# A change to a kernel

A Trainium2 kernel in raw Bass. Each change is traced through the code before it is run; then its result is given, and at the end why.

## The inputs

From the reference program:

~~~python
kernel_name = 'mk_gnn_resnorm_d2_gnn_r32_cf1a9b'
~~~

The reference program's inputs, by name, type and shape:

~~~text
x: float32 [3125, 128]
src: int32 [100000]
dst: int32 [100000]
L0_gnn_W_l0: float32 [128, 128]
L0_gnn_b_l0: float32 [128]
L0_gnn_W_r0: float32 [128, 128]
L0_gnn_W_l1: float32 [128, 128]
L0_gnn_b_l1: float32 [128]
L0_gnn_W_r1: float32 [128, 128]
L1_gnn_W_in: float32 [128, 256]
L1_gnn_b_in: float32 [256]
L1_gnn_router_W: float32 [3, 512, 8]
L1_gnn_router_b: float32 [3, 8]
L1_gnn_weak_W: float32 [3, 4, 256, 256]
L1_gnn_weak_b: float32 [3, 4, 256]
L1_gnn_strong_W1: float32 [3, 4, 256, 512]
L1_gnn_strong_b1: float32 [3, 4, 512]
L1_gnn_strong_W2: float32 [3, 4, 512, 256]
L1_gnn_strong_b2: float32 [3, 4, 256]
L1_gnn_conf_W: float32 [3, 256, 1]
L1_gnn_conf_b: float32 [3, 1]
L1_gnn_W_out: float32 [256, 128]
L1_gnn_b_out: float32 [128]
~~~

## The kernel

This version passes the check below. Parts that the changes do not touch are left out, as marked.

~~~python
from contextlib import ExitStack
import concourse.bass as bass
from concourse import mybir
from concourse.alu_op_type import AluOpType as ALU
ACT = mybir.ActivationFunctionType
F32 = mybir.dt.float32
F32R = mybir.dt.float32r
BF16 = mybir.dt.bfloat16
I32 = mybir.dt.int32
U32 = mybir.dt.uint32
EPE = mybir.EngineType.PE
EDVE = mybir.EngineType.DVE
EPOOL = mybir.EngineType.Pool
EACT = mybir.EngineType.Activation
P = 128
N = 3125
E = 100000
S = 25
CE = 125
C = E // CE
CP = 100
CJ = C // CP
W = 4
NW = S * P // W
WC = W * S
T = C + NW
G = 8
B16 = 16
RS = 8
GA = 4 * WC
PAD = 512 - GA
NOH = 4
NST = 2
EC = (NST + 1) * WC
FAR = 384
TP = 400
ABSENT_DST = 8000
# ... lines 38 to 44 left out
H = 256
# ... lines 46 to 60 left out
XW = 264
# ... lines 62 to 70 left out
def build(nc, x, src, dst, Wl0, bl0, Wr0, Wl1, bl1, Wr1, W_in, b_in, router_W, router_b, weak_W, weak_b,
          strong_W1, strong_b1, strong_W2, strong_b2, conf_W, conf_b, W_out, b_out, out):
    with ExitStack() as ctx:
# ... lines 74 to 79 left out
        psum = ctx.enter_context(nc.psum_tensor("psum", [P, 8, 512], F32))
# ... lines 81 to 89 left out
        arena = sb("arena", [P, 103900], BF16)
        used = [0, P]
        def carve(shape, dt, rows=P):
            n = 1
            for k in shape:
                n *= k
            cols = n * (1 if dt == BF16 else 2)
            a = arena[0:rows, used[0]:used[0] + cols]
            used[0] += cols
            assert used[0] <= 103900, used[0]
            a = a if dt == BF16 else a.bitcast(dt)
            names = "abcd"[:len(shape)]
            if len(shape) > 1:
                a = a.rearrange(f"p ({' '.join(names)}) -> p {' '.join(names)}", **dict(zip(names[1:], shape[1:])))
            return a
        adj = carve([NW * WC], BF16)
        build_from = used[0]
        zeros_b = carve([P], BF16)
        iota2 = carve([P, 2], BF16)
        lo_of = carve([T], BF16, CE)
        lead_of = carve([T // G * NST], BF16, CE)
        loc_of = carve([T // G * (G - NST)], BF16, CE)
        iota_e = carve([EC, 2], BF16)
        w_off = carve([T // G], I32, 1)
        w_rel = carve([T // G * (G - NST)], I32, 1)
        oh1 = carve([NOH, B16 // 2, P, 2], BF16, CE)
        wf = oh1[0:1].rearrange("p b n c z -> p (b n c z)")[:, 0:2 * T].bitcast(F32)
        first_w = carve([8, WC], BF16)
        tables_from = used[0]
        step_no = carve([T], F32)
        wdiff = carve([TP], F32, CE)
        iota_f = carve([P], F32)
        ones_b = carve([512], BF16)
        first = carve([4, CE], BF16, 1)
        last_w = carve([CJ], I32, CP)
# ... lines 125 to 130 stand in the diff
        used[0] = tables_from
        oh2 = carve([NOH, B16 // G * (G - NST) // 2, WC, 2], BF16, CE)
        ohe = carve([2, B16 // G, EC, 2], BF16, CE)
        assert tables_to <= used[0]
        EK = 2 * CJ * CE * 2
        used[0] = NW * WC - (5 * EK + 2 * CJ * TP)
        tail_from = used[0]
        edge_src = carve([2, CJ, CE], I32, CP)
# ... lines 139 to 144 stand in the diff
        used[0] = build_from
        ring = carve([NK, SK, BN], BF16)
        x_all_from = used[0]
        x_all = carve([S, D], F32)
        used[0] = x_all_from
        aggx = carve([BN], F32)
        xT = carve([BN], F32)
        st = carve([TB, 3, H], BF16)
        assert used[0] <= x_all_from + 2 * S * D
        used[0] = 0
        hs = carve([S, 3, H], BF16)
        recip = carve([S * P], F32)
        assert used[0] == S * 2 * H * 2
        halves = nc.alloc_sbuf_tensor_at("halves", [P, S, 2, H], F32R, offset=arena_at)
        weights_from = used[0]
        w1 = carve([3 * NS, 2, M], F32)
        w2 = carve([NS, FT, H], F32)
        weights_to = used[0]
        used[0] = weights_from
        w1f = carve([23 * 2 * M], F32)
        one_w = w1f[:, 20 * 2 * M:22 * 2 * M].rearrange("p (f n) -> p f n", f=FT)
        no_w = w1f[:, 22 * 2 * M:23 * 2 * M]
# ... lines 167 to 173 left out
        wl = [carve([D], F32) for _ in range(2)]
        wr = [carve([D], F32) for _ in range(2)]
        w_in = carve([H], F32)
        w_out = carve([2, D], F32)
        bl = [carve([D], F32) for _ in range(2)]
# ... lines 179 to 190 left out
        tabs = carve([6, SLOTS], I32, 1)
# ... lines 192 to 203 left out
        assert used[0] <= build_from, used[0]
        used[0] = weights_from
        h_new = nc.alloc_sbuf_tensor_at("h_new", [P, S, H], F32, offset=arena_at + 2 * used[0])
        used[0] += 2 * S * H
        assert used[0] <= weights_to
        used[0] = build_from
        ring3 = nc.alloc_sbuf_tensor_at("ring3", [P, 3, SK, BN], BF16, offset=arena_at + 2 * used[0])
        used[0] += 3 * SK * BN
        wide_b = nc.alloc_sbuf_tensor_at("wide_b", [P, SK, BN], F32R, offset=arena_at + 2 * used[0])
        assert used[0] + 2 * SK * BN == x_all_from
        wide_a = nc.alloc_sbuf_tensor_at("wide_a", [P, SK, BN], F32R, offset=arena_at + 2 * x_all_from)
        adj32 = (wide_a, wide_b)
        used[0] = build_from
# ... lines 217 to 221 left out
        assert used[0] <= x_all_from, used[0]
# ... lines 223 to 226 left out
        part_no = sb("part_no", [P, 1], F32)
# ... lines 228 to 242 left out
        zrow = sb("zrow", [P, XW], F32)
# ... lines 244 to 252 left out
        s_in = sem("edges_in"); s_const = sem("constants"); s_v = sem("vector_steps"); s_past = sem("chunks_past")
        s_gath = sem("keys_gathered"); s_tab = sem("offsets_ready"); s_lo = sem("sources_ready"); s_pad = sem("edges_padded")
        s_gread = sem("keys_read")
        s_oh1 = sem("source_one_hots"); s_oh2 = sem("window_one_hots"); s_ohe = sem("leading_one_hots"); s_step = sem("superstep_summed")
        s_stage = sem("first_window_staged"); s_wide = sem("new_windows_copied"); s_first = sem("first_window_added"); s_zero = sem("adjacency_zeroed")
# ... lines 258 to 272 left out
        s_zx = sem("sorted_rows_zeroed"); s_zrow = sem("zero_row_ready")
# ... lines 274 to 297 left out
        LJ = (CJ - 1) * CP * CE
# ... lines 299 to 320 left out
        def layout(eng, copy, ks):
            view = adj.rearrange("p (w s d) -> p s w d", s=S, d=W)
            NWB = BN // W
            def block_pieces(b, head=False):
                for k in ks:
                    if not head:
                        eng.wait_ge(s_dump[k], b * 16)
                    for s in range(SK):
                        ins = copy(ring[:, k, s].rearrange("p (w d) -> p w d", d=W),
                                   view[:, k * SK + s, bass.ds(b * NWB, NWB)])
                    ins.then_inc(s_rel[k], 1)
# ... lines 332 to 335 left out
        def _(sp):
            sp.wait_ge(s_pad, 2)
            for a, b in ((edge_src, src), (edge_dst, dst)):
                sp.dma_start(a[:, 0], b.rearrange("(j p e) -> p j e", p=CP, e=CE)).then_inc(s_in, 16)
                sp.dma_start(a[:, 1, 0:CJ - 1], b[CE:CE + LJ].rearrange("(j p e) -> p j e", p=CP, e=CE)).then_inc(s_in, 16)
                sp.dma_start(a[0:CP - 1, 1, CJ - 1], b[CE + LJ:E].rearrange("(p e) -> p e", e=CE)).then_inc(s_in, 16)
            for l in range(NL):
# ... lines 343 to 346 left out
                sp.dma_start(rbias[:, l, 0:NE], router_b[l:l + 1].broadcast_to((P, NE))).then_inc(s_wt, 16)
                sp.dma_start(rbias[:, l, NE:NE + 1], conf_b[l:l + 1].broadcast_to((P, 1))).then_inc(s_wt, 16)
# ... lines 349 to 352 left out
            sp.wait_ge(s_zrow, 1)
            for e in range(NE):
                n = CAP // P
                sp.dma_start(xs_d[e * CAP:(e + 1) * CAP].rearrange("(p r) c -> p (r c)", p=P).rearrange("p (n z) -> p n z", n=n),
                              zrow[:, :].unsqueeze(1).broadcast_to((P, n, XW))).then_inc(s_zx, 16)
            sp.dma_start(h_rows[P * S:P * S + SLOTS * M].rearrange("(p r) f -> p r f", p=P),
                         zrow[:, 0:H].unsqueeze(1).broadcast_to((P, SLOTS * M // P, H))).then_inc(s_zx, 16)
# ... lines 360 to 373 left out
            for o, i in ((bl[0], bl0), (bl[1], bl1), (b_outb, b_out), (b_inb, b_in)):
                sp.dma_start(o, i.unsqueeze(0).broadcast_to((P, i.shape[0]))).then_inc(s_wt, 16)
            def expert_weights(l):
# ... lines 377 to 381 left out
                sp.dma_start(b2[:, 0:NS], strong_b2[l:l + 1].broadcast_to((P, NS, H))).then_inc(s_wexp, 16)
# ... lines 383 to 476 left out
                for b in range(NB):
                    if p == 2 and b:
                        first_pieces(b)
                        expert_states(p, b)
                    elif p > 2:
                        for k in range(NK):
                            if b or k > 2:
                                expert_piece(p, b, k)
                        if b == 1:
                            sp.wait_ge(c_lo, len(UNITS) * (p - 2))
                            expert_weights(p - 2)
                        expert_states(p, b)
                slots_in(p)
                for u in range(len(UNITS)):
                    new_states_in(p, u)
                    if 3 <= u < 6 and p < 4:
                        expert_piece(p + 1, 0, u - 3)
            for b in range(NB):
                final_residual_in(b)
            sp.wait_ge(f_st[0], 16 * 3 + 16)
            sp.wait_ge(f_st[1], 16 * 2)
        @block.gpsimd
# ... lines 499 to 518 stand in the diff
                    w_off[0:1, bass.ds(i * RS, RS)], engines=(EPOOL,), min_val=0, max_val=(NW - G - 1) * WC,
                    skip_runtime_bounds_check_because="a window's offset")
                for u in range(RS):
                    pool.wait_ge(s_stage, i * RS + u + 1)
                    pool.wait_ge(s_wide, i * RS + u + 1)
                    pool.wait_ge(s_first, i * RS + u + 1)
                    a = adj[:, bass.ds(off[u], WC)]
                    pool.tensor_tensor(a, first_w[:, u % 8], a, ALU.add).then_inc(s_first, 1)
            with pool.Fori(0, T // G // RS) as i:
                adds(i)
            pool.memset(ones_s[:, :], 1.0).then_inc(s_prep, 1)
            pool.iota(eno[:, :], [[1, NE]], base=0, channel_multiplier=0, allow_small_or_imprecise_dtypes=True).then_inc(s_prep, 1)
            for l in range(NL):
                pool.memset(rw[:, l, 2:4, NE:NE + 1], 0.0).then_inc(s_prep, 1)
            pool.iota(cap0[:, :], [[CAP, NE]], base=0, channel_multiplier=0, allow_small_or_imprecise_dtypes=True).then_inc(s_prep, 1)
            pool.iota(nxt[:, :], [[CAP, NE]], base=0, channel_multiplier=0, allow_small_or_imprecise_dtypes=True).then_inc(s_prep, 1)
            pool.iota(slot_no[:, :], [[1, SLOTS]], base=0, channel_multiplier=0, allow_small_or_imprecise_dtypes=True).then_inc(s_prep, 1)
            pool.iota(fulls[:, :], [[M, 13]], base=0, channel_multiplier=0, allow_small_or_imprecise_dtypes=True).then_inc(s_prep, 1)
            pool.iota(row_no[:, :], [[P, 2]], base=0, channel_multiplier=1, allow_small_or_imprecise_dtypes=True).then_inc(s_prep, 1)
            pool.iota(spare[:, :, :], [[M, SLOTS], [P, 2]], base=P * S, channel_multiplier=1, allow_small_or_imprecise_dtypes=True).then_inc(s_prep, 1)
            pool.iota(goal[:, :], [[1, S]], base=0, channel_multiplier=S, allow_small_or_imprecise_dtypes=True).then_inc(s_prep, 1)
            pool.memset(sel[:, :, :], 0.0).then_inc(s_prep, 1)
            for l in range(NL):
                pool.memset(b1v[:, l, 0:NS, 2:FT], 0.0).then_inc(s_prep, 1)
            pool.wait_ge(s_first, T // G + 1)
            pool.wait_ge(s_wide, T // G + 1)
# ... lines 545 to 586 left out
                        pool.wait_ge(a_hst, 16 * NB)
                    elif j == 0:
                        pool.wait_ge(a_ldh, 16 * NB * (p - 2))
                    J = slot(p, j)
                    if J:
                        pool.wait_ge(b_sc[(J - 1) % 2], 32 * ((J - 1) // 2 + 1))
                    for h in range(2):
                        pool.wait_ge(b_yr, 2 * J + h + 1)
                        pool.indirect_dma_start(h_rows, bass.IndirectOffsetOnAxis(ap=idx[:, j % 2, h:h + 1], axis=0), ybuf[:, j % 2, h], None,
                                                compute_op=ALU.add).then_inc(b_sc[j % 2], 16)
            for b in range(NB):
                pool.wait_ge(f_done, b + 1)
                last = b == NB - 1
                n0, m = b * BN, TB - 1 if last else TB
                pool.dma_start(out[n0:n0 + m * P].rearrange("(t p) d -> p t d", p=P), rfin[b % 2][:, 0:m]).then_inc(f_st[b % 2], 16)
                if last:
                    pool.dma_start(out[(S - 1) * P:N], rfin[b % 2][0:N - (S - 1) * P, TB - 1]).then_inc(f_st[b % 2], 16)
        @block.vector
        def _(v):
            v.nop().then_inc(s_aggf, 1)
            v.nop().then_inc(s_fd, 2)
            n = [0]
            def link(ins):
# ... lines 610 to 619 stand in the diff
            link(v.tensor_scalar(key_a[:], edge_src[:], 7, 2, ALU.logical_shift_right, ALU.logical_shift_left))
            link(v.tensor_scalar(key_b[:], edge_dst[:], 3, None, ALU.bitwise_and))
            link(v.tensor_tensor(key_a[:], key_a[:], key_b[:], ALU.bitwise_or))
            link(v.tensor_tensor(delta[:, 1], key_a[:, 1], key_a[:, 0], ALU.subtract))
            link(v.tensor_copy(first[:, 1], key_a[0:1, 0, 0]))
            link(v.tensor_scalar(key_a[:], edge_dst[:], 5, 3, ALU.logical_shift_right, ALU.logical_shift_left))
            link(v.tensor_tensor(delta[:, 2], key_a[:, 1], key_a[:, 0], ALU.subtract))
            link(v.tensor_copy(first[:, 2], key_a[0:1, 0, 0]))
            link(v.tensor_scalar(key_a[:], edge_dst[:], 2, 7, ALU.logical_shift_right, ALU.bitwise_and))
            link(v.scalar_tensor_tensor(delta[:, 3], key_a[:, 1], 1.0, key_a[:, 0], ALU.add, ALU.subtract))
            link(v.tensor_copy(first[:, 3], key_a[0:1, 0, 0]))
            link(v.tensor_scalar(last_w[:, :], edge_dst[:, 0, :, CE - 1], 2, None, ALU.logical_shift_right))
            link(v.tensor_tensor(chunk_end[:, :], last_w[:, :], chunk_no[:, :], ALU.add))
            def compare(m):
                if m >= 2:
                    v.wait_ge(s_gath, m - 1)
                for j in range(CJ):
                    ins = v.tensor_scalar(past[:, m % 2, j], step_no[0:CP, m * TP:(m + 1) * TP], chunk_end[:, j:j + 1], None, ALU.is_gt)
                ins.then_inc(s_past, 1)
            link(v.memset(passed[:, 0:1], -1.0))
            compare(0)
            for m in range(T // TP):
                t0 = m * TP
                if m + 1 < T // TP:
                    compare(m + 1)
                v.wait_ge(s_gath, m + 1)
                h = 4 * (m % 2)
                link(v.tensor_tensor(wdiff[:, :], psum[0:CE, h, 0:TP], step_no[0:CE, t0:t0 + TP], ALU.subtract))
                link(v.scalar_tensor_tensor(wdiff[:, :], wdiff[:, :], 512.0, psum[0:CE, h + 1, 0:TP], ALU.mult, ALU.add))
                by_step = wdiff.rearrange("p (u z) -> p u z", z=G)
                chunks = psum[0:CE, h + 3, 0:TP].rearrange("p (u z) -> p u z", z=G)
                nu, u0 = TP // G, m * (TP // G)
                v.tensor_scalar(loc_of[:, u0 * (G - NST):(u0 + nu) * (G - NST)].rearrange("p (u z) -> p u z", z=G - NST), by_step[:, :, NST:G], -1.0, float(P), ALU.max, ALU.min)
                v.tensor_copy(passed[:, 1:nu + 1], chunks[:, :, G - 1])
                link(v.tensor_scalar(lead_far, by_step[:, :, 0:NST], -float(FAR), float(FAR), ALU.max, ALU.min))
                link(v.tensor_tensor(lead, passed[:, 0:nu].unsqueeze(2).broadcast_to((CE, nu, NST)), chunks[:, :, 0:NST], ALU.subtract))
                v.tensor_copy(passed[:, 0:1], passed[:, nu:nu + 1])
# ... lines 657 to 672 stand in the diff
                shape = (CE, n // 2, cols, 2)
                every = iotas[0:CE, 0:cols].unsqueeze(1).broadcast_to(shape)
                v.tensor_tensor(oh, every, keys.rearrange("p (n o z) -> p n o z", z=2, o=1).broadcast_to(shape), ALU.is_equal).then_inc(ready, 1)
            def one_hots(i, q):
                n = k * (G - NST)
                one_hot(oh2[:, q], iota2, loc_of[:, bass.ds(i * (NOH * n) + q * n, n)], n, WC, s_oh2)
                one_hot(oh1[:, q], iota2, lo_of[:, bass.ds(i * (NOH * B16) + q * B16, B16)], B16, P, s_oh1)
            def leading_one_hots(i, q):
                n = k * NST
                one_hot(ohe[:, q % 2], iota_e, lead_of[:, bass.ds(i * (NOH * n) + q * n, n)], n, EC, s_ohe)
            def batches(i, head=False):
                for q in range(NOH):
                    if not head:
                        v.wait_ge(s_step, i * (NOH * k) + (q + 1 - NOH) * k)
                    one_hots(i, q)
                    if not head or q >= 2:
                        v.wait_ge(s_step, i * (NOH * k) + (q - 1) * k)
                    leading_one_hots(i, q)
            v.wait_ge(s_lo, T // TP)
            v.wait_ge(s_const, 8)
            batches(0, head=True)
            with v.Fori(1, T // B16 // NOH) as i:
                batches(i)
            v.wait_ge(s_first, T // G + 1)
            v.wait_ge(s_wide, T // G + 1)
# ... lines 698 to 702 left out
            for t0, t1 in ((0, 20), (20, 25)):
                xs = x_all[:, t0:t1]
                r = rest[:, 0:t1 - t0]
                link(v.tensor_copy(hs[:, t0:t1, 0, 0:D], xs))
                link(v.tensor_tensor(r, xs, hs[:, t0:t1, 0, 0:D], ALU.subtract))
                link(v.tensor_copy(hs[:, t0:t1, 1, 0:D], r))
                link(v.tensor_tensor(hs[:, t0:t1, 2, 0:D], r, hs[:, t0:t1, 1, 0:D], ALU.subtract))
# ... lines 710 to 714 left out
            for p in range(2):
                def one_block(b):
                    steps = [0]
                    def do(ins):
                        steps[0] += 1
                        ins.then_inc(s_v, 1)
# ... lines 721 to 724 left out
                    def taken(ins):
                        ins.then_inc(s_fd, 1)
# ... lines 727 to 735 left out
                    for h in range(2):
                        v.wait_ge(s_agg, at(AGG_BANKS, p, b, (2 if p == 0 else 0) + h + 1))
                        v.tensor_tensor(half(aggT[:, 0], h), psum[:, h, 0:HN], recip[:, bass.ds(b * BN + h * HN, HN)],
                                        ALU.mult).then_inc(s_aggf, 1)
                    res = hblk[:, :, 0:D] if p == 0 else rblk
                    for k, (t0, t1) in enumerate(GROUPS):
                        u = tmp[:, t0:t1, 0:D]
                        v_in = item(k)[:, 0:(t1 - t0) * D].rearrange("p (t d) -> p t d", d=D)
                        taken(v.tensor_tensor(u, v_in, bl[p].unsqueeze(1).broadcast_to((P, t1 - t0, D)), ALU.add))
# ... lines 745 to 755 left out
                def split(r, width, do):
                    u = tmp[:, :, 0:width]
                    do(v.tensor_copy(st[:, :, 0, 0:width], r))
                    do(v.tensor_tensor(u, r, st[:, :, 0, 0:width], ALU.subtract))
                    do(v.tensor_copy(st[:, :, 1, 0:width], u))
                    do(v.tensor_tensor(st[:, :, 2, 0:width], u, st[:, :, 1, 0:width], ALU.subtract))
                def layernorm(b, do, k):
                    for t in range(TB):
                        ins = v.bn_stats(bs[:, t], rblk[:, t])
                    do(ins)
                    v.memset(ex[:, 1], LN_EPS)
                    for t in range(TB):
                        ins = v.bn_aggr(ba[:, t], bs[:, t])
                    do(ins)
# ... lines 770 to 773 left out
                    for t in range(TB):
                        ins = v.tensor_scalar(rblk[:, t], rblk[:, t], ba[:, t, 0:1], rr[:, 0, t:t + 1], ALU.subtract, ALU.mult)
                    do(ins)
# ... lines 777 to 779 left out
            def step(ins):
                m[0] += 1
                ins.then_inc(s_v2, 1)
# ... lines 783 to 785 left out
            step(v.tensor_tensor(upto[:, :, :], eno[:, :].unsqueeze(2).broadcast_to((P, NE, NE)), eno[:, :].unsqueeze(1).broadcast_to((P, NE, NE)), ALU.is_ge))
            v.tensor_copy(binm[:, :, :], binc[:, :].unsqueeze(2).broadcast_to((P, 2, P))).then_inc(s_wcv, 1)
# ... lines 788 to 794 left out
            def wide_t(a):
                return a.unsqueeze(2).broadcast_to((P, TB, NE))
            def positions(p, b):
                i = blk(p, b)
                v.wait_ge(a_rank, i + 1)
                step(v.tensor_tensor(rk[:, :, :], psum[:, 7, P:P + TB * NE].rearrange("p (t e) -> p t e", e=NE),
                                     nxt[:, :].unsqueeze(1).broadcast_to((P, TB, NE)), ALU.add))
# ... lines 802 to 805 left out
                v.tensor_tensor(one, gt[:, :, :], rk[:, :, :], ALU.mult)
                step(v.tensor_tensor(two, gu[:, :, :], rk[:, :, :], ALU.mult))
# ... lines 808 to 813 left out
                step(v.tensor_copy(pay[:, :, :, H + 1], goal[:, b * TB:(b + 1) * TB].unsqueeze(1).broadcast_to((P, 2, TB))))
                v.nop().then_inc(a_pos, 1)
            def logits(p, b):
# ... lines 817 to 820 left out
                if p == 2:
# ... lines 822 to 824 left out
                    v.tensor_tensor(mixed, hin[:, :].unsqueeze(2).broadcast_to((P, TB, NE + 1)), bag[:, :].unsqueeze(1).broadcast_to((P, TB, NE + 1)), ALU.mult)
                    step(v.tensor_tensor(la, lp, rb0[:, :].unsqueeze(1).broadcast_to((P, TB, NE + 1)), ALU.add))
                    step(v.tensor_tensor(la, la, mixed, ALU.add))
                else:
                    step(v.tensor_tensor(la, lp, rbias[:, l:l + 1].broadcast_to((P, TB, NE + 1)), ALU.add))
                v.nop().then_inc(a_logf, 1)
            def choose(p, b):
                i = blk(p, b)
                v.tensor_scalar(ex[:, 1], lg[:, :, NE], -1.0, 87.0, ALU.mult, ALU.min)
                for t in range(TB):
                    ins = v.max(mx[:, t], lg[:, t, 0:NE])
                step(ins)
                v.tensor_tensor(ex[:, 0], mx[:, :, 1], mx[:, :, 0], ALU.subtract)
                for t in range(TB):
                    ins = v.max_index(ix[:, t], mx[:, t], lg[:, t, 0:NE])
                step(ins)
                v.nop().then_inc(a_ex, 1)
                every = eno[:, :].unsqueeze(1).broadcast_to((P, TB, NE))
# ... lines 843 to 849 left out
                step(v.tensor_tensor(g12[:, 0], rr[:, 0], rr[:, 1], ALU.mult))
                step(v.tensor_tensor(g12[:, 1], g12[:, 0], ee[:, 0], ALU.mult))
            def aggregates(p, b):
                i = blk(p, b)
                if p > 2:
                    for t in range(TB):
                        v.wait_ge(e_part, (i - NB) * TB + t + 1)
                        v.scalar_tensor_tensor(tmp[:, t], psum[:, t, 0:H], rcol[:, b * TB + t:b * TB + t + 1], tmp[:, t], ALU.mult, ALU.add).then_inc(a_sumf, 1)
                    return
                for q in range(2):
                    h = q
                    v.wait_ge(a_sum, sums_before(i) + q + 1)
                    v.tensor_tensor(half(aggx, h), psum[:, q, 0:HN], recip[:, b * BN + h * HN:b * BN + (h + 1) * HN], ALU.mult).then_inc(a_sumf, 1)
            def groups(b):
# ... lines 864 to 866 left out
                for g, (t0, t1) in enumerate(PAIRS):
                    v.wait_ge(a_grp, 6 * i + g + 1)
                    v.tensor_tensor(hblk[:, t0:t1], psum[:, 4 + g, 0:(t1 - t0) * H].rearrange("p (t f) -> p t f", f=H),
                                    b_inb.unsqueeze(1).broadcast_to((P, t1 - t0, H)), ALU.add).then_inc(a_grpf, 1)
# ... lines 871 to 874 left out
                for g, (t0, t1) in enumerate(PAIRS):
                    v.wait_ge(a_grp, 6 * i + g + 4)
                    for t in range(t0, t1):
                        ins = v.scalar_tensor_tensor(pay[:, 0, t, 0:H], b_inb, hin[:, t:t + 1], psum[:, 4 + g, (t - t0) * H:(t - t0 + 1) * H], ALU.mult, ALU.add)
                    ins.then_inc(a_grpf, 1)
                v.wait_ge(a_grpf, 6 * i + 6)
                v.nop().then_inc(a_pay0, 1)
            def per_slot(a, width):
                return a.unsqueeze(2).broadcast_to((P, a.shape[1], width))
            def per_expert(a, n):
                return a.unsqueeze(1).broadcast_to((P, n, NE))
            run, fill, ends, taken, size = (cnt[:, k] for k in range(5))
            expert, first_of, off, held, rows, u, strong, w = (tj[:, k] for k in range(8))
            def table_counts(early):
                step(v.tensor_tensor(run, nxt[:, :], cap0[:, :], ALU.subtract))
                if early:
                    step(v.tensor_scalar(size, run, float(1 - M), None, ALU.add))
                else:
                    step(v.scalar_tensor_tensor(run, taken, -float(M), run, ALU.mult, ALU.add))
                over = wide[:, 0, 0:NE * 13].rearrange("p (e n) -> p e n", n=13)
                step(v.tensor_tensor(over, (size if early else run).unsqueeze(2).broadcast_to((P, NE, 13)), fulls[:, :].unsqueeze(1).broadcast_to((P, NE, 13)), ALU.is_gt))
                step(v.tensor_reduce(fill, over, AX, ALU.add))
                sums = wide[:, 1, 0:NE * NE].rearrange("p (e n) -> p e n", n=NE)
                step(v.tensor_tensor(sums, upto[:, :, :], fill.unsqueeze(1).broadcast_to((P, NE, NE)), ALU.mult))
                step(v.tensor_reduce(ends, sums, AX, ALU.add))
                if early:
                    step(v.tensor_tensor(size, fill, ends, ALU.subtract))
                    step(v.tensor_scalar(size, size, float(EARLY), 0.0, ALU.add, ALU.max))
                    step(v.tensor_tensor(taken, size, fill, ALU.min))
            def table_experts(early):
# ... lines 905 to 907 left out
                step(v.tensor_tensor(past_e, per_slot(slot_no[:, 0:n], NE), per_expert(ends, n), ALU.is_ge))
                step(v.tensor_reduce(expert[:, 0:n], past_e, AX, ALU.add))
                step(v.tensor_tensor(prod, past_e, per_expert(fill, n), ALU.mult))
                step(v.tensor_reduce(first_of[:, 0:n], prod, AX, ALU.add))
                step(v.tensor_tensor(off[:, 0:n], slot_no[:, 0:n], first_of[:, 0:n], ALU.subtract))
                step(v.tensor_tensor(past_e, per_expert(eno[:, :], n), per_slot(expert[:, 0:n], NE), ALU.is_equal))
                step(v.tensor_tensor(prod, past_e, per_expert(run, n), ALU.mult))
                step(v.tensor_reduce(held[:, 0:n], prod, AX, ALU.add))
                if not early:
                    step(v.tensor_tensor(prod, past_e, per_expert(taken, n), ALU.mult))
                    step(v.tensor_reduce(rows[:, 0:n], prod, AX, ALU.add))
            def table_places(p, early):
# ... lines 920 to 924 left out
                step(v.scalar_tensor_tensor(left, off_n, -float(M), held[:, 0:n], ALU.mult, ALU.add))
                step(v.tensor_tensor(valid[:, some], per_slot(left, 2), row_no[:, :].unsqueeze(1).broadcast_to((P, n, 2)), ALU.is_gt))
                step(v.tensor_tensor(lost[:, some], valid[:, some], spare[:, some], ALU.mult))
                step(v.tensor_tensor(lost[:, some], spare[:, some], lost[:, some], ALU.subtract))
                if not early:
                    step(v.tensor_tensor(off_n, off_n, rows_n, ALU.add))
                step(v.tensor_scalar(u_n, off_n, float(M), None, ALU.mult))
                step(v.scalar_tensor_tensor(u_n, e_n, float(CAP), u_n, ALU.mult, ALU.add))
                step(v.tensor_scalar(tabs[0:1, 0, some], u_n[0:1], float(NE * CAP - M), None, ALU.min))
                step(v.tensor_scalar(e_n, e_n, float(NE - 1), None, ALU.min))
                step(v.tensor_scalar(strong_n, e_n, float(NS), None, ALU.is_ge))
                step(v.scalar_tensor_tensor(u_n, e_n, -16.0, strong_n, ALU.add, ALU.mult))
                step(v.scalar_tensor_tensor(u_n, u_n, 8.0, e_n, ALU.add, ALU.add))
                step(v.tensor_scalar(tabs[0:1, 1, some], u_n[0:1], 512.0, None, ALU.mult))
                step(v.tensor_scalar(u_n, e_n, 2.0, -29.0, ALU.mult, ALU.add))
                step(v.tensor_tensor(u_n, u_n, strong_n, ALU.mult))
                step(v.tensor_scalar(tabs[0:1, 2, some], u_n[0:1], 22.0, 512.0, ALU.add, ALU.mult))
                step(v.scalar_tensor_tensor(w_n, e_n, -8.0, strong_n, ALU.add, ALU.mult))
                step(v.tensor_scalar(tabs[0:1, 3, some], w_n[0:1], 10.0, float(FT * H), ALU.add, ALU.mult))
                step(v.tensor_scalar(tabs[0:1, 4, some], w_n[0:1], 4.0, float(H), ALU.add, ALU.mult))
                step(v.tensor_scalar(tabs[0:1, 5, some], e_n[0:1], float(FT), float(l * NE * FT), ALU.mult, ALU.add))
                v.nop().then_inc(b_tab, 1)
            def slots(p):
# ... lines 948 to 963 left out
                for j in range(SLOTS):
# ... lines 965 to 972 left out
                    step(v.tensor_tensor(idf[:, j % 2], xsl[:, J % 3, :, H + 1], valid[:, j], ALU.mult))
# ... lines 974 to 982 left out
                    for h in range(2):
# ... lines 984 to 986 left out
                        v.tensor_scalar(ybuf[:, j % 2, h], ybuf[:, j % 2, h], xsl[:, J % 3, h, H:H + 1], None, ALU.mult).then_inc(b_yr, 1)
            def low_half(p, u):
                t0, t1 = UNITS[u]
                v.wait_ge(c_hi, len(UNITS) * (p - 2) + u + 1)
                v.tensor_tensor(halves[:, t0:t1, 1], h_new[:, t0:t1], halves[:, t0:t1, 0].bitcast(F32), ALU.subtract).then_inc(c_lo, 1)
            def final(b):
                r = rfin[b % 2]
                for k, (t0, t1) in enumerate(GROUPS):
                    v.wait_ge(f_out, 2 * b + k + 1)
                    v.tensor_tensor(tmp[:, t0:t1, 0:D], psum[:, 6 + k, 0:(t1 - t0) * D].rearrange("p (t d) -> p t d", d=D),
                                    b_outb.unsqueeze(1).broadcast_to((P, t1 - t0, D)), ALU.add).then_inc(f_outf, 1)
# ... lines 998 to 1000 left out
                for t in range(TB):
                    ins = v.bn_stats(bs[:, t], r[:, t])
                step(ins)
                v.memset(ex[:, 1], LN_EPS)
                for t in range(TB):
                    ins = v.bn_aggr(ba[:, t], bs[:, t])
                step(ins)
# ... lines 1008 to 1011 left out
                for t in range(TB):
                    ins = v.tensor_scalar(r[:, t], r[:, t], ba[:, t, 0:1], rr[:, 0, t:t + 1], ALU.subtract, ALU.mult)
                step(ins)
                v.nop().then_inc(f_done, 1)
            for p in range(2, 5):
                step(v.tensor_copy(nxt[:, :], cap0[:, :]))
                for b in range(NB):
                    if b and p > 2:
                        logits(p, b - 1)
                        choose(p, b - 1)
                    if b:
                        positions(p, b - 1)
                    if b == NB - 1:
                        table_counts(early=True)
                        table_experts(early=True)
                        table_places(p, early=True)
                    aggregates(p, b)
                    if p == 2 and b < NB - 1:
                        logits(p, b)
                        groups(b)
                        choose(p, b)
                slots(p)
                if p < 4:
                    for k in range(len(UNITS)):
                        low_half(p, k)
                else:
                    for b in range(NB):
                        final(b)
# ... lines 1040 to 1050 stand in the diff
                    skip_runtime_bounds_check_because="a window's offset")
                for u in range(RS):
                    banks = psum[:, u % 4 * 2:u % 4 * 2 + 2]
                    act.wait_ge(s_step, i * RS + u + 1)
                    if not head or u >= 8:
                        act.wait_ge(s_first, i * RS + u - 6)
                    act.copy(first_w[:, u % 8], banks[:, 0, 0:WC]).then_inc(s_stage, 1)
                    act.wait_ge(s_wide, i * RS + u + 1)
                    act.copy(adj[:, bass.ds(off[u] + WC, G * WC)].rearrange("p (b n) -> p b n", b=2), banks[:, :, WC:WC + GA]).then_inc(s_wide, 1)
            supersteps(0, head=True)
            with act.Fori(1, T // G // RS) as i:
                supersteps(i)
            act.wait_ge(s_first, T // G + 1)
            act.wait_ge(s_wide, T // G + 1)
            layout(act, act.copy, (1, 3))
            act.wait_ge(s_xsp, 1)
            act.nop().then_inc(s_fa, 2)
            for p in range(2):
                def one_block(b):
                    for k, (t0, t1) in enumerate(GROUPS):
                        act.wait_ge(s_ta, at(ACT_ITEMS, p, b, k + 1))
                        act.copy(hT[:, 0, t0 * P:t1 * P], psum[:, 4 + k, 0:(t1 - t0) * P]).then_inc(s_fa, 1)
                    if p == 1:
# ... lines 1074 to 1077 left out
            def turned(p, b):
                i = blk(p, b)
                if p == 2:
                    for g, (t0, t1) in enumerate(GROUPS):
                        act.wait_ge(a_turn, turns_before(i) + g + 1)
                        act.copy(xT[:, t0 * P:t1 * P], psum[:, 4 + g, 0:(t1 - t0) * P]).then_inc(a_turnf, 1)
                    return
                for f in range(4):
                    for g, (t0, t1) in enumerate(GROUPS):
                        act.wait_ge(a_turn, turns_before(i) + 2 * f + g + 1)
                        act.copy(turned_all[:, f, t0 * P:t1 * P], psum[:, 5 + g, 0:(t1 - t0) * P]).then_inc(a_turnf, 1)
            def widen(p, b, k):
# ... lines 1090 to 1097 left out
                act.copy(adj32[m % 2][:, :, :], ring3[:, m % 3]).then_inc(e_conv, 1)
# ... lines 1099 to 1107 left out
            def rows(p, b):
                i = blk(p, b)
                if p == 2:
                    act.wait_ge(a_pay0, b + 1)
                    act.copy(pay[:, 1, :, 0:H], pay[:, 0, :, 0:H]).then_inc(a_pay, 1)
# ... lines 1113 to 1115 left out
                act.copy(pay[:, 0, :, 0:H], tmp)
                act.copy(pay[:, 1, :, 0:H], tmp).then_inc(a_pay, 1)
            def high_half(p, u):
                t0, t1 = UNITS[u]
                act.wait_ge(c_in[u], 16 * (p - 1))
                act.copy(halves[:, t0:t1, 0], h_new[:, t0:t1]).then_inc(c_hi, 1)
            def slots(p):
                for j in range(SLOTS):
# ... lines 1124 to 1129 left out
                    act.copy(xsT[:, j % 2].rearrange("p f n -> p (f n)"), psum[:, 4, 0:2 * M]).then_inc(b_xT, 1)
# ... lines 1131 to 1133 left out
            for p in range(2, 5):
# ... lines 1135 to 1149 left out
                            widen(p, b, 4)
                        else:
                            for k in range(2, NK):
                                widen(p, b, k)
                        if b + 1 < NB:
                            widen(p, b + 1, 0)
                    low_sums(p, NB - 1)
                    turned(p, NB - 1)
                    rows(p, NB - 1)
                    exponents(p, NB - 1)
                slots(p)
                if p < 4:
                    for u in range(len(UNITS)):
                        high_half(p, u)
                        if u == 3 or u == 4:
                            widen(p + 1, 0, u - 3)
                else:
                    for b in range(NB):
                        for f in range(2):
                            for g, (t0, t1) in enumerate(GROUPS):
                                act.wait_ge(f_turn, 4 * b + 2 * f + g + 1)
                                act.copy(hT[:, f, t0 * P:t1 * P], psum[:, 4 + g, 0:(t1 - t0) * P]).then_inc(f_turnf, 1)
                        act.wait_ge(f_ex, b + 1)
# ... lines 1173 to 1178 stand in the diff
                    pe.wait_ge(s_gread, m - 1)
                    pe.wait_ge(s_lo, m - 1)
                h = 4 * (m % 2)
                for o, keys in ((h, (2, 3)), (h + 1, (1,)), (h + 2, (0,))):
                    for k in keys:
                        pe.matmul(psum[0:CE, o, 0:TP], first[0:1, k], ones_b[0:1, 0:TP], start=(k == keys[0]), stop=False)
                        for j in range(CJ):
                            pe.matmul(psum[0:CE, o, 0:TP], delta[:, k, j], past[:, m % 2, j], start=False, stop=(j == CJ - 1 and k == keys[-1]))
                for j in range(CJ):
                    mm = pe.matmul(psum[0:CE, h + 3, 0:TP], ones_b[0:CP, 0:CE], past[:, m % 2, j], start=(j == 0), stop=(j == CJ - 1))
# ... lines 1189 to 1195 stand in the diff
                    if q % 2 == 0:
                        n = 2 * k * (G - NST)
                        _, rel = nc.values_load_multi_w_load_instructions(
                            w_rel[0:1, bass.ds(i * (NOH // 2 * n) + q // 2 * n, n)], engines=(EPE,), min_val=0, max_val=G * WC + PAD,
                            skip_runtime_bounds_check_because="a window's offset in its superstep")
                    pe.wait_ge(s_oh1, i * NOH + q + 1)
                    pe.wait_ge(s_oh2, i * NOH + q + 1)
                    pe.wait_ge(s_ohe, i * NOH + q + 1)
                    for g in range(k):
                        u = q * k + g
                        bank = psum[:, u % 4 * 2:u % 4 * 2 + 2].rearrange("p b n -> p (b n)")
                        if not head or u >= 4:
                            pe.wait_ge(s_wide, i * RS + u - 2)
                        pe.matmul(bank[:, 512:514], zeros_b[:, :], zeros_b[:, 0:2], start=True, stop=False, skip_group_check=True)
                        for z in range(G):
                            n = (g * G + z) // 2
                            if z < NST:
                                cols = (z + 2) * WC
                                pe.matmul(bank[:, 0:cols], oh1[:, q, n, :, z % 2], ohe[:, q % 2, g, 0:cols, z], start=(z == 0), stop=False, skip_group_check=True)
                                continue
                            mm = pe.matmul(bank[:, bass.ds(rel[(q % 2 * k + g) * (G - NST) + z - NST], WC)], oh1[:, q, n, :, z % 2],
                                           oh2[:, q, (g * (G - NST) + z - NST) // 2, :, z % 2], start=False, stop=(z == G - 1), skip_group_check=True)
                        mm.then_inc(s_step, 1)
            for o in range(8):
# ... lines 1220 to 1225 stand in the diff
            pe.wait_ge(s_xsp, 1)
            pe.wait_ge(s_wt, 16 * (NL * (8 + 2 * NS) + 1 + 10))
            pe.wait_ge(s_prep, 14 + 2 * NL)
            for p in range(2):
                def one_block(b):
                    def summed(k, h, s):
                        for part in range(3):
                            mm = pe.matmul(psum[:, h, 0:HN], hs[:, k * SK + s, part, 0:P], half(ring[:, k, s], h),
                                           start=(k == 0 and s == 0 and part == 0), stop=(k == NK - 1 and s == SK - 1 and part == 2))
                        return mm
                    def counted(k, h, s):
                        return pe.matmul(psum[:, 2 + h, 0:HN], ones_s[:, :], half(ring[:, k, s], h),
                                         start=(k == 0 and s == 0), stop=(k == NK - 1 and s == SK - 1))
                    pe.wait_ge(s_aggf, at(AGG_BANKS, p, b, 1))
                    for k in range(NK):
                        pe.wait_ge(s_ring[k], (b + NB * p + 1) * 16)
                        if p:
                            pe.wait_ge(s_hs[k], 16 * p)
                        if k < NK - 1:
                            for s in range(SK):
                                for h in range(2):
                                    mm = summed(k, h, s)
# ... lines 1248 to 1293 left out
            def ranks(p, b):
# ... lines 1295 to 1299 left out
                for t in range(TB):
                    mm = pe.matmul(psum[:, 7, P + (t + 1) * NE:P + (TB + 1) * NE], ones_s[:, :],
                                   sel[:, t:t + 1].broadcast_to((P, TB - t, NE)), start=False, stop=(t == TB - 1), skip_group_check=True)
# ... lines 1303 to 1518 left out
~~~

## The check

Each version is built for the chip and then run in the instruction-level simulator with its race detector on. The run must end, and the outputs must be finite and agree with the reference within bounds. A version can fail by a data race, a semaphore race, a deadlock, NaN or inf, wrong values, a read of memory that it has not written, or a refusal by the build. The simulator fills memory that was never written with NaN and refuses most reads of bytes that still belong to an earlier tile.

## Change 1, to the kernel above

~~~diff
--- before.py
+++ after.py
@@ -125,6 +125,7 @@
         chunk_no = carve([CJ], I32, CP)
         chunk_end = carve([CJ], F32, CP)
         passed = carve([TP // G + 1], F32, CE)
+        prior = carve([TP // G + 1], F32, 1)
         lead = carve([TP // G, NST], F32, CE)
         lead_far = carve([TP // G, NST], F32, CE)
         tables_to = used[0]
@@ -139,6 +140,7 @@
         edge_dst = carve([2, CJ, CE], I32, CP)
         key_a = carve([2, CJ, CE], I32, CP)
         key_b = carve([2, CJ, CE], I32, CP)
+        deltas_from = used[0]
         delta = carve([4, CJ, CE], BF16, CP)
         past = carve([2, CJ, TP], BF16, CP)
         assert used[0] == NW * WC
@@ -499,20 +501,15 @@
         def _(pool):
             pool.memset(zrow[:, :], 0.0).then_inc(s_zrow, 1)
             pool.nop().then_inc(s_first, 1)
-            pool.memset(edge_src[:, 1], 0).then_inc(s_pad, 1)
-            pool.memset(edge_dst[:, 1], ABSENT_DST).then_inc(s_pad, 1)
+            pool.iota(iota_f[:, :], [[1, P]], base=0, channel_multiplier=0, allow_small_or_imprecise_dtypes=True).then_inc(s_const, 1)
+            pool.iota(part_no[:, :], [[0, 1]], base=0, channel_multiplier=1, allow_small_or_imprecise_dtypes=True).then_inc(s_const, 1)
+            pool.memset(zeros_b[:, :], 0.0).then_inc(s_const, 1)
+            pool.memset(ones_b[:, :], 1.0).then_inc(s_const, 1)
             pool.iota(chunk_no[:, :], [[CP, CJ]], base=0, channel_multiplier=1).then_inc(s_const, 1)
             pool.iota(step_no[:, :], [[1, T]], base=0, channel_multiplier=0, allow_small_or_imprecise_dtypes=True).then_inc(s_const, 1)
             pool.iota(iota2[:, :, :], [[1, P], [0, 2]], base=0, channel_multiplier=0, allow_small_or_imprecise_dtypes=True).then_inc(s_const, 1)
-            pool.iota(iota_f[:, :], [[1, P]], base=0, channel_multiplier=0, allow_small_or_imprecise_dtypes=True).then_inc(s_const, 1)
-            pool.memset(ones_b[:, :], 1.0).then_inc(s_const, 1)
-            pool.iota(part_no[:, :], [[0, 1]], base=0, channel_multiplier=1, allow_small_or_imprecise_dtypes=True).then_inc(s_const, 1)
-            pool.memset(zeros_b[:, :], 0.0).then_inc(s_const, 1)
             pool.iota(iota_e[:, :, :], [[1, EC], [-WC, 2]], base=-WC, channel_multiplier=0, allow_small_or_imprecise_dtypes=True).then_inc(s_const, 1)
-            pool.memset(adj[:, 0:tail_from].bitcast(I32), 0).then_inc(s_zero, 1)
-            pool.wait_ge(s_gath, T // TP)
-            pool.memset(adj[:, tail_from:NW * WC].bitcast(I32), 0).then_inc(s_zero, 1)
-            pool.wait_ge(s_zero, 2)
+            pool.wait_ge(s_zero, 3)
             pool.wait_ge(s_tab, 1)
             def adds(i):
                 _, off = nc.values_load_multi_w_load_instructions(
@@ -610,10 +607,14 @@
                 n[0] += 1
                 ins.then_inc(s_v, 1)
                 v.wait_ge(s_v, n[0])
-            v.wait_ge(s_in, 96)
-            v.wait_ge(s_const, 7)
+            v.memset(edge_src[96:CP, 1, CJ - 1], 0).then_inc(s_pad, 1)
+            v.memset(edge_dst[96:CP, 1, CJ - 1], ABSENT_DST).then_inc(s_pad, 1)
+            v.wait_ge(s_const, 2)
             link(v.tensor_scalar(ident[:, :], iota_f, part_no[:, 0:1], None, ALU.is_equal))
             link(v.tensor_scalar(tri[:, :], iota_f, part_no[:, 0:1], None, ALU.is_gt))
+            v.memset(prior[:, 0:1], 0.0)
+            v.wait_ge(s_const, 6)
+            v.wait_ge(s_in, 96)
             link(v.tensor_scalar(key_a[:], edge_src[:], 127, None, ALU.bitwise_and))
             link(v.tensor_tensor(delta[:, 0], key_a[:, 1], key_a[:, 0], ALU.subtract))
             link(v.tensor_copy(first[:, 0], key_a[0:1, 0, 0]))
@@ -657,16 +658,17 @@
                 link(v.scalar_tensor_tensor(lead_of[:, u0 * NST:(u0 + nu) * NST].rearrange("p (u z) -> p u z", z=NST), lead, float(WC), lead_far, ALU.mult, ALU.add))
                 link(v.scalar_tensor_tensor(wf[:, t0:t0 + TP], psum[0:1, h + 3, 0:TP], -1.0, step_no[0:1, t0:t0 + TP], ALU.mult, ALU.add))
                 v.nop().then_inc(s_gread, 1)
-            w4 = wf[:, :].rearrange("o (s g) -> o s g", g=G)
-            base = step_no[0:1, 0:T // G]
-            v.memset(base[:, 0:1], 0.0)
-            link(v.tensor_copy(base[:, 1:T // G], w4[:, 0:T // G - 1, G - 1]))
-            v.tensor_scalar(w_off[:, :], base, float(WC), None, ALU.mult)
-            link(v.tensor_tensor(w4, w4, base.unsqueeze(2).broadcast_to((1, T // G, G)), ALU.subtract))
-            link(v.tensor_scalar(step_no[0:1, 0:T], wf[:, :], 5.0, float(PAD), ALU.is_ge, ALU.mult))
-            pads = step_no[0:1, 0:T].rearrange("o (s g) -> o s g", g=G)
-            v.scalar_tensor_tensor(w_rel[:, :].rearrange("o (s g) -> o s g", g=G - NST), w4[:, :, NST:G], float(WC), pads[:, :, NST:G], ALU.mult, ALU.add).then_inc(s_tab, 1)
-            v.wait_ge(s_zero, 2)
+                w4 = wf[:, t0:t0 + TP].rearrange("o (s g) -> o s g", g=G)
+                link(v.tensor_copy(prior[:, 1:nu + 1], w4[:, :, G - 1]))
+                v.tensor_scalar(w_off[:, u0:u0 + nu], prior[:, 0:nu], float(WC), None, ALU.mult)
+                later = w4[:, :, NST:G]
+                link(v.tensor_tensor(later, later, prior[:, 0:nu].unsqueeze(2).broadcast_to((1, nu, G - NST)), ALU.subtract))
+                v.tensor_copy(prior[:, 0:1], prior[:, nu:nu + 1])
+                pads = wdiff[0:1, 0:nu * (G - NST)].rearrange("o (s g) -> o s g", g=G - NST)
+                link(v.tensor_scalar(pads, later, 5.0, float(PAD), ALU.is_ge, ALU.mult))
+                ins = v.scalar_tensor_tensor(w_rel[:, u0 * (G - NST):(u0 + nu) * (G - NST)].rearrange("o (s g) -> o s g", g=G - NST), later, float(WC), pads, ALU.mult, ALU.add)
+                if m == T // TP - 1:
+                    ins.then_inc(s_tab, 1)
             v.wait_ge(s_tab, 1)
             k = B16 // G
             def one_hot(oh, iotas, keys, n, cols, ready):
@@ -1040,11 +1042,18 @@
         @block.scalar
         def _(act):
             act.nop().then_inc(s_wide, 1)
+            def cleared(a, b):
+                n = (b - a) // 400
+                act.copy(adj[:, a:b].bitcast(F32).rearrange("p (n z) -> p n z", z=200), zrow[:, 0:200].unsqueeze(1).broadcast_to((P, n, 200))).then_inc(s_zero, 1)
+            act.wait_ge(s_zrow, 1)
+            cleared(0, tail_from)
+            act.wait_ge(s_past, 1)
+            cleared(tail_from, deltas_from)
             for m in range(T // TP):
                 act.wait_ge(s_gath, m + 1)
                 act.copy(lo_of[:, m * TP:(m + 1) * TP], psum[0:CE, 4 * (m % 2) + 2, 0:TP]).then_inc(s_lo, 1)
+            cleared(deltas_from, NW * WC)
             act.wait_ge(s_tab, 1)
-            act.wait_ge(s_zero, 2)
             def supersteps(i, head=False):
                 _, off = nc.values_load_multi_w_load_instructions(
                     w_off[0:1, bass.ds(i * RS, RS)], engines=(EACT,), min_val=0, max_val=(NW - G - 1) * WC,
@@ -1173,6 +1182,9 @@
                         act.activation(ee[:, 0], ex[:, 0], ACT.Sqrt).then_inc(f_exd, 1)
         @block.tensor
         def _(pe):
+            pe.wait_ge(s_const, 4)
+            for _ in range(64):
+                pe.matmul(psum[:, 7, :], zeros_b[:, :], ones_b[:, :], start=True, stop=True)
             for m in range(T // TP):
                 pe.wait_ge(s_past, m + 1)
                 if m >= 2:
@@ -1189,7 +1201,6 @@
                 mm.then_inc(s_gath, 1)
             pe.wait_ge(s_gread, T // TP)
             pe.wait_ge(s_lo, T // TP)
-            pe.wait_ge(s_tab, 1)
             k = B16 // G
             def supersteps(i, head=False):
                 for q in range(NOH):
@@ -1220,6 +1231,7 @@
                 for c in range(4):
                     pe.matmul(psum[:, o, c * P:(c + 1) * P], zeros_b[:, :], zeros_b[:, :], start=True, stop=False, skip_group_check=True)
             pe.wait_ge(s_const, 8)
+            pe.wait_ge(s_tab, 1)
             supersteps(0, head=True)
             with pe.Fori(1, T // B16 // NOH) as i:
                 supersteps(i)
~~~

### Trace

1. Hunks in order.
 - `prior = carve([TP // G + 1], F32, 1)` is added to the tables region.
 - `deltas_from` marks the start of `delta`.
 - Pool: both pad memsets and both `adj` memsets go, with `wait_ge(s_gath, 4)`. The eight `s_const` producers are reordered, and Pool now waits `s_zero` at 3.
 - Vector, start: two pad memsets of rows 96 to 99, `s_const` waits at 2 and 6, and a memset of `prior[0]`.
 - Vector, loop: `w_off` and `w_rel` are computed per `m`, with `wdiff[0:1]` as scratch. The wait on `s_zero` goes.
 - Scalar: three `cleared` copies write `adj`. The wait on `s_zero` goes.
 - Tensor: `s_const` at 4 and 64 matmuls into bank 7. The `s_tab` wait moves behind the bank zeroing.

2. Space. The tables in BF16 columns are: step_no 3200, wdiff 800, iota_f 256, ones_b 512, first 500, three 16s, passed 102, prior 102, lead 200, lead_far 200. The sum is 5920. `oh2` takes 4*6*100*2 = 4800 and `ohe` takes 2*2*300*2 = 2400, so 7200 in all. `assert tables_to <= used[0]` holds and the arena's peak is unchanged.

3. Tail layout. `tail_from` = 80000 - (20000 + 6400) = 53600. edge_src, edge_dst, key_a and key_b take 4000 each, so `deltas_from` = 69600. delta ends at 73600 and past at 80000. The clears have lengths 53600, 16000 and 10400, which are 134, 40 and 26 blocks of 400 columns, with no remainder. All of `adj` is covered. The source is 200 of zrow's 264 F32 columns, written by Pool before `s_zrow` reaches 1, and ACT waits for that. The largest copy has 26800 elements per partition, below the 64K limit that the Trainium skill's ScalarE page gives.

4. Do the pad memsets cover what the loads leave? The loads write `[:, 0]`, `[:, 1, 0:7]` and `[0:99, 1, 7]`; the last source is 100000 - 125 - 87500 = 12375 = 99*125 elements. Only row 99 of `j = 7` remains, and rows 96 to 99 are set. SP's `wait_ge(s_pad, 2)` orders rows 96 to 98 before the load. Vector reads after `s_in` 96 (six loads of 16). Closed.

5. `s_const` counts: iota_f 1, part_no 2, zeros_b 3, ones_b 4, chunk_no 5, step_no 6, iota2 7, iota_e 8. All come from Pool. Each Q7 core takes its share in order and completion needs all eight, so the counts rise in that order. `ident` and `tri` need 1 and 2, and wait 2. The warm-up needs 3 and 4, and waits 4. chunk_no and step_no need 5 and 6, and wait 6. The one-hots wait 8, as do the supersteps. Each wait covers its readers.

6. Is `cleared(53600, 69600)` safe after `s_past` 1? Every Vector read of the edges and keys, up to `last_w` and `chunk_end`, is inside `link`, which waits `s_v`. `compare(0)` follows and increments `s_past` once, on its last column. `compare` reads only step_no and chunk_end. The edge loads were awaited through `s_in`, so they are ordered too. Closed.

7. Is `cleared(69600, 80000)` safe? It stands after the loop's `wait_ge(s_gath, 4)`. The increment sits on the last matmul of m = 3, and the Trainium skill's TensorE page says matmuls start and complete in program order, so all reads of `delta` and `past` are done. The Vector writes to them precede `s_past` 4, which PE awaited. Closed.

8. ACT no longer waits on `s_zero`. Can its superstep copies meet its own clears, or Pool's adds come early? Pool waits `s_zero` 3. In the head (u = 0..7), ACT awaits `s_step` 1; PE awaited `s_lo` 4 before that, and ACT is a strict FIFO with the first two clears in front of those copies. The third clear lies at 69600 and up, while the head covers the first 64 of 1600 steps; a step advances at most one window, so it writes below (64 + 9)*100 = 7300. From i = 1, `wait_ge(s_first, 2)` needs Pool's first add, hence `s_zero` 3. Closed. Vector's layout waits `s_first` 201, so its lost wait is covered as well.

9. Per-`m` tables. Old: base[s] = last of step s-1, base[0] = 0. New: `prior[1:51]` takes `w4[:, :, 7]` before the subtraction, under `link`; `prior[0]` is 0 at m = 0, and afterwards the carried `prior[50]`. For m = 0, u0 = 0, `w_off[0:50]` and `w_rel[0:300]`; m = 2 gives `w_off[100:150]`; m = 3 gives 150:200 and 900:1200, the full sizes. `later` excludes z = 0, 1, which the old `w_rel` did not use either. Pads are (value >= 5)*112 on the subtracted values, as before. The values agree.

10. Same-engine ordering on Vector. The `prior[0]` memset has many linked operations behind it before its first read. The carry copy follows the linked subtraction and precedes the linked pads. `w_off` is read elsewhere only after `s_tab`, which is on the last instruction of m = 3. For `wdiff` as scratch, loc_of's read lies several links earlier. The final `scalar_tensor_tensor` of m = 2 reads pads without a link, and the next write of `wdiff` at m = 3 follows. Could that overtake the read? It is a write after a read on a strict FIFO, and the VectorE page has the next operation start after the pipe empties (earlier if not held); its measured hazard is a read after a write. In addition, that write needs `s_gath` 4. Not fully fenced by a semaphore, but the stream order keeps the read first.

11. Do the last pads conflict with `oh2`, which overlays step_no and wdiff? Vector's `wait_ge(s_tab, 1)` precedes `batches`. ones_b and first are last read by PE before `s_gath` 4, which Vector awaited. `wf` shares row 0 of oh1, and is also finished at `s_tab`. Closed.

12. Warm-up: zeros_b [128,128] by ones_b [128,512], one full bank, start and stop both set. Bank 7 is next used by m = 1 (h + 3) with `start=True` at j = 0, on the same queue, after all 64. No other engine reads bank 7 before `s_gath` 2. Closed.

13. PE zeroing the banks before `s_tab`: it waits `s_gread` 4 and `s_lo` 4. The nop that raises `s_gread` follows the linked read of bank h + 3, and the added lines read no PSUM. The register loads of `w_rel` come after the moved `s_tab` wait. Closed.

14. Cycles? Vector raises s_pad first, then SP loads, Vector raises s_past, PE s_gath, ACT s_lo and s_zero, Vector s_tab. ACT's first clear needs only zrow. PE's m = 2 needs s_gread 1 and s_lo 1, both reachable. No cycle.

15. Weighing. No fault was found in the printed lines. The riskiest new access is ACT's clearing of the tail while PE still gathers; `act.wait_ge(s_past, 1)` together with the split at `deltas_from` closes it. The small residue is the unlinked reuse of `wdiff` in step 10. The forecast is a pass.

Verdict before the run: it passes the check (chance of passing: 86 in 100).

### Result

The version failed with a data race.

~~~text
RaceCondition: Single-core race (core 0)
WRITE(arena) without proper synchronization with prior op READ(arena) which is DVE instruction #53, but this WRITE is only synchronized with DVE instructions through #52.
Prior Instruction I-3108 : DVE TensorScalarPtr wait:S[vector_steps]>=28 out=[dt.int32@arena_set+42292:[[51950, 1], [1, 300]]] in=[dt.float32@arena_set+43494:[[51950, 1], [8, 50], [1, 6]], 100, dt.float32@arena_set+49588:[[51950, 1], [1, 300]]] op0=AluOpType.mult reverse0=False op1=AluOpType.add reverse1=False apply_transpose=False is_tensor_scalar_addr=False is_scalar_tensor_tensor=True is_tensor_tensor_scan=False negate_second_output=False 
Current Instruction I-3119 : DVE TensorTensor wait:S[keys_gathered]>=2 out=[dt.float32@arena_set+49588:[[51950, 125], [1, 400]]] in=[dt.float32@psum_set+2048:[[4096, 125], [1, 400]], dt.float32@arena_set+48388:[[51950, 125], [1, 400]]] op=AluOpType.subtract  update:S[vector_steps]++1
~~~

## Trying a fix

Step 10 saw this access but judged it safe. The prior READ, DVE #53, is the m = 0 `scalar_tensor_tensor` into `w_rel`; its last input is `pads`, 300 floats of `wdiff` at 49588. The WRITE is the m = 1 subtraction into `wdiff`, at the same address. The last completion waited for is that of the linked `pads` operation, #52. Only m = 3 gives #53 an increment. `keys_gathered` >= 2 does not help: PE raises it after `s_past` 2, which `compare(1)` raised before #53. In the same way `s_gath` 4 rests on `compare(3)`, ahead of the m = 2 read. Reusing `wdiff` as scratch set this off. The repair here waits for each read before the next m. One `link` does so for m = 0, 1 and 2 without new space; m = 3 has `s_tab`.

~~~diff
--- before.py
+++ after.py
@@ -670,4 +670,6 @@
                 if m == T // TP - 1:
                     ins.then_inc(s_tab, 1)
+                else:
+                    link(ins)
             v.wait_ge(s_tab, 1)
             k = B16 // G
~~~

`link` makes Vector wait for the last read of `pads` before it goes on to the next m, so the write of `wdiff` is ordered for all three reuses. It adds three to `s_v` and to `n[0]` alike; later users of `s_v` in left-out lines likely start from `n[0]`, as the change already altered that count. No space or cycle is added. A race hidden behind this one, such as ACT's third clear beside its first window copies, is the main remaining risk. Chance of passing: 88 in 100.

The patched version passed the check.

The run confirms that no reported race is left in the simulator and that the longer `s_v` count does no harm there; the forecast's remark on its later users was a guess at left-out lines. The patched version was not run on a chip. The link cures the fault and keeps the whole change. The wait need not stand at the end of the trip: any place before the next trip's write of `wdiff` would do. No other printed place shows this slip.

## Why change 1 failed

A loop whose compute instructions reuse scratch needs, between a trip's last reader and the next trip's first writer, a wait that implies the reader's completion or, where both are on one engine, that or an explicit drain. Before the change `wdiff` had this: its last readers in a trip stood ahead of linked operations, and the pads went to `step_no` once, after the loop.

On a chip the outcome is unclear: VectorE is strict FIFO, and eight `compare` instructions stand between the pair in the first two reuses but none in the third. The Trainium skill's VectorE page has a held instruction start only after every earlier Vector instruction has finished, and an instruction that is not held can start earlier.

The trace in hindsight. Step 10 went wrong. It found the right two instructions, though in trips m = 2 and m = 3 and not in the reported trips, then closed the pair: "It is a write after a read on a strict FIFO", "Not fully fenced by a semaphore, but the stream order keeps the read first". It assumed that queue order satisfies the race detector.

The step also leaned on "that write needs `s_gath` 4", without asking which Vector instruction that count rests on. The earliest pair, m = 0 to m = 1, was not traced. The printed `if m == T // TP - 1:` shows that `ins` signals nothing on earlier trips. Step 15 called the fault a residue; the patched version passes with that one gap closed.

To carry over. When a loop in this kernel reuses a scratch buffer, take the last reader of each trip and the first writer of the next, and ask whether any wait between them implies that reader's completion; the order of VectorE's queue does not satisfy the race detector.
